# A change to a kernel

A Trainium2 kernel in raw Bass. Each change is traced through the code before it is run; then its result is given, and at the end why.

## The inputs

The reference program's inputs, by name, type and shape:

~~~text
x: float32 [12500, 16]
src: int32 [400000]
dst: int32 [400000]
edge_attr_8: float32 [400000, 8]
node_vec1: float32 [12500, 1]
L0_gnn_W1: float32 [16, 96]
L0_gnn_a_src1: float32 [3, 32]
L0_gnn_a_dst1: float32 [3, 32]
L0_gnn_b1: float32 [96]
L0_gnn_W2: float32 [96, 32]
L0_gnn_a_src2: float32 [1, 32]
L0_gnn_a_dst2: float32 [1, 32]
L0_gnn_b2: float32 [32]
L0_gnn_Wf: float32 [32, 16]
L0_gnn_bf: float32 [16]
L1_gnn_W1: float32 [16, 32]
L1_gnn_b1: float32 [32]
L1_gnn_gamma: float32 [32]
L1_gnn_beta: float32 [32]
L1_gnn_W2: float32 [32, 16]
L1_gnn_b2: float32 [16]
L2_gnn_W1: float32 [64, 32]
L2_gnn_b1: float32 [64]
L2_gnn_W2: float32 [16, 64]
L2_gnn_b2: float32 [16]
L3_gnn_W_msg_tp: float32 [16, 8, 16]
L3_gnn_W_msg_lin: float32 [16, 16]
L3_gnn_W_upd_tp: float32 [16, 16, 16]
L3_gnn_W_upd_lin: float32 [16, 16]
~~~

## The kernel

This version passes the check below. Parts that the changes do not touch are left out, as marked.

~~~python
import numpy as np
import concourse.bass as bass
from concourse import mybir
from contextlib import ExitStack
F32 = mybir.dt.float32
BF16 = mybir.dt.bfloat16
F16 = mybir.dt.float16
I32 = mybir.dt.int32
ALU = mybir.AluOpType
ACT = mybir.ActivationFunctionType
AX = mybir.AxisListType
P = 128
N, E = 12500, 400000
LANE = E // P
CH = 125
NCH = LANE // CH
PAIRS = NCH // 2
GRP = 5
NG = CH // GRP
DG = 4
DC = DG * GRP
SG = NG - DG
SC = SG * GRP
LS = NCH * SC
NT = 100
NP = NT * P
XT = 25
# ... lines 28 to 35 stand in the diff
MJ = -(-NT // MR)
H1, C1 = 3, 32
C2 = 32
HID = 64
DE = 8
BIG = 1e30
SELU_ALPHA, SELU_SCALE = 1.6732632423543772, 1.0507009873554805
class Chain:
    def __init__(self, eng, sem):
        self.eng, self.sem, self.n, self.base, self.starts = eng, sem, 0, [], []
    def loose(self, ins):
        self.n += 1
        ins.then_inc(self.sem, 1)
    def wait(self):
        self.eng.wait_ge(self.sem, sum(self.base[1:], self.base[0]) + self.n if self.base else self.n)
    def __call__(self, ins):
        self.loose(ins)
        self.wait()
    def enter(self, i, per):
        self.base.append(i * per)
        self.starts.append(self.n)
    def leave(self, count, per):
        assert self.n - self.starts[-1] == per, (self.n - self.starts[-1], per)
        self.n = self.starts.pop() + count * per
        self.base.pop()
def over_chunks(eng, body, chain=None, per=0):
    with eng.Fori(0, PAIRS) as j:
        if chain:
            chain.enter(j, 2 * per)
        body(2 * j, 0, j)
        body(2 * j + 1, 1, j)
        if chain:
            chain.leave(PAIRS, 2 * per)
    body(NCH - 1, 0, PAIRS)
def cols(i, n=CH):
    return bass.ds(i * n, n)
def rows(ap, lane=LANE):
    return ap[0:P * lane, :].rearrange("(p c) f -> p c f", p=P)
def bc(ap, shape, axis):
    return ap.unsqueeze(axis).to_broadcast(shape)
class Ctx:
    def __init__(self, nc, stack):
        self.nc, self.stack, self.count = nc, stack, 0
    def sb(self, name, shape, dt=F32):
        return self.stack.enter_context(self.nc.sbuf_tensor(name, shape, dt))[tuple(slice(None) for _ in shape)]
    def ps(self, name, shape, dt=F32):
        return self.stack.enter_context(self.nc.psum_tensor(name, shape, dt))[tuple(slice(None) for _ in shape)]
    def sem(self, name):
        sem = self.stack.enter_context(self.nc.semaphore(name))
        self.stack.callback(self.nc.sync.sem_clear, sem)
        return sem
    def pool_dma_sem(self, name):
        sem = self.stack.enter_context(self.nc.semaphore(name))
        self.stack.callback(self.nc.gpsimd.sem_clear, sem)
        self.stack.callback(self.nc.gpsimd.dma_reset, range(sem.num, sem.num + 1))
        return sem
    def dram(self, name, shape, dt=F32):
        return self.nc.dram_tensor(name, shape, dt).ap()
def scope(k):
    return Ctx(k.nc, k.stack.enter_context(ExitStack()))
def node_linear(k, name, src, w, out, K, M):
    groups = NT // GRP
    with ExitStack() as st:
        c = Ctx(k.nc, st)
        stage = [c.sb(f"{name}_stage{b}", [P, GRP, K]) for b in range(2)]
        tT = [c.sb(f"{name}_tT{b}", [K, GRP * P]) for b in range(2)]
        pT = [c.ps(f"{name}_pT{b}", [K, 1024]) for b in range(2)]
        pO = [c.ps(f"{name}_pO{b}", [P, 512]) for b in range(2)]
        staged, transposed, copied, product, evacuated = (
            c.sem(name + s) for s in ("_staged", "_transposed", "_copied", "_product", "_evacuated"))
        with k.nc.Block() as block:
            @block.vector
            def _(v):
                def stage_group(n, b, first=False):
                    if not first:
                        v.wait_ge(transposed, n - 1)
                    v.tensor_copy(stage[b][:, :, :], src[:, cols(n, GRP), :]).then_inc(staged, 1)
                def evacuate(n, b):
                    v.wait_ge(product, n + 1)
                    v.tensor_copy(out[:, cols(n, GRP), :],
# ... lines 116 to 118 left out
                with v.Fori(0, groups // 2 - 1) as j:
# ... lines 120 to 123 left out
                evacuate(groups - 2, 0)
                evacuate(groups - 1, 1)
            @block.scalar
            def _(a):
# ... lines 128 to 130 left out
                with a.Fori(0, groups // 2) as j:
# ... lines 132 to 134 left out
            def _(pe):
# ... lines 136 to 154 left out
                with pe.Fori(1, groups // 2 - 1) as j:
# ... lines 156 to 159 left out
                transpose(groups - 1, 1)
                multiply(groups - 2, 0)
                multiply(groups - 1, 1)
# ... lines 163 to 207 left out
def store_nodes(k, name, parts, table):
    with ExitStack() as st:
        c = Ctx(k.nc, st)
        stored = c.sem(name + "_stored")
        with k.nc.Block() as block:
            @block.sync
            def _(s):
                at = 0
                view = table[0:NP, :].rearrange("(t p) f -> p t f", p=P)
                for part in parts:
                    w = part.shape[2]
                    s.dma_start(view[:, :, at:at + w], part).then_inc(stored, 16)
# ... lines 220 to 275 left out
def mend_tables(k, name, order, first_id):
    tab = k.dram(name + "_tab", [NP, 3])
    with ExitStack() as st:
# ... lines 279 to 290 left out
        with k.nc.Block() as block:
# ... lines 292 to 297 left out
            def _(v):
# ... lines 299 to 301 left out
                ch(v.tensor_tensor(row[:, 1:2], row[:, 1:2], k.part[:, :], ALU.is_equal))
                ch(v.tensor_tensor(row[:, 1:2], row[:, 1:2], row[:, 2:3], ALU.mult))
                ch(v.tensor_scalar(spare[:, :], k.part[:, :], float(E), None, ALU.add))
# ... lines 305 to 383 left out
def setup(k, x, src, dst):
    c = k
    with ExitStack() as st:
# ... lines 387 to 393 left out
        with k.nc.Block() as block:
# ... lines 395 to 411 left out
            def _(g):
                g.iota(iota_i[:, :], pattern=[[1, P]], base=0, channel_multiplier=0).then_inc(step, 1)
                g.iota(part_i[:, :], pattern=[[0, 1]], base=0, channel_multiplier=1).then_inc(step, 1)
            @block.vector
            def _(v):
# ... lines 417 to 421 left out
                ch(v.tensor_copy(c.iota[:, :], iota_i[:, :]))
                ch(v.tensor_copy(c.part[:, :], part_i[:, :]))
                ch(v.tensor_scalar(c.ident[:, :], c.iota[:, :], c.part[:, 0:1], None, ALU.is_equal))
                ch(v.tensor_scalar(c.before[:, :], c.iota[:, :], c.part[:, 0:1], None, ALU.is_gt))
# ... lines 426 to 429 left out
                ch(v.tensor_scalar(c.earlier[:, (GRP - 1) * P:], c.iota[:, :], c.part[:, 0:1], None, ALU.is_lt))
                ch(v.memset(c.node_mask[:, :], 1.0))
                ch(v.memset(c.node_mask[:, FULL + 1:NT], 0.0))
                ch(v.tensor_scalar(c.node_mask[:, FULL:FULL + 1], c.part[:, 0:1], float(REST), None, ALU.is_lt))
# ... lines 434 to 451 left out
def order_tables(k, name, counts, order, lane_edges):
    with ExitStack() as st:
# ... lines 454 to 466 left out
        with k.nc.Block() as block:
# ... lines 468 to 472 left out
            def _(g):
                g.iota(idx[:, :], pattern=[[P, NT]], base=E, channel_multiplier=1).then_inc(iotad, 1)
            @block.vector
            def _(v):
# ... lines 477 to 488 left out
                ch(v.tensor_scalar(lane0[:, :], k.iota[:, :], float(lane_edges), float(lane_edges), ALU.mult, ALU.add))
# ... lines 490 to 512 left out
def scan_chunk(v, ch, data, keep, carry, F, op=ALU.mult, op1=ALU.add, at=0):
# ... lines 514 to 517 left out
def histograms(k, c, name):
# ... lines 519 to 537 left out
    def vector(v, ch, i, q):
        at = bass.ds(i * CH + q * GRP, GRP)
        v.wait_ge(used, i * NG + q + 1)
        for o, (lo, hi) in enumerate(digits_of):
            v.tensor_tensor(oh_lo[o][:, :, :], bc(lo[:, at], [P, GRP, P], 2),
                            bc(k.iota[:, :], [P, GRP, P], 1), ALU.is_equal).then_inc(ready, 1)
            v.tensor_tensor(oh_hi[o][:, :, :], bc(hi[:, at], [P, GRP, NT], 2),
                            bc(k.iota[:, 0:NT], [P, GRP, NT], 1), ALU.is_equal).then_inc(ready, 1)
# ... lines 546 to 564 left out
class Side:
    def __init__(self, vector, tensor, steps, ranges, vector_first=None, vector_last=None, tensor_first=None,
# ... lines 567 to 569 left out
        self.groups = sum(end - start for start, end, _ in ranges)
# ... lines 571 to 584 left out
def gat_gather(k, name, table, F, heads, edges, maxes, carry, side):
    FX = F - heads
    with ExitStack() as st:
# ... lines 588 to 592 left out
        side = side(k, c, name + "h")
# ... lines 594 to 597 left out
        with k.nc.Block() as block:
# ... lines 599 to 603 left out
            def _(v):
                ch = Chain(v, step)
                ch(v.memset(carry[:, 0:heads], -BIG))
                side.vector_first(v)
                def chunk(i, b, j):
                    side.vector_groups(v, ch, i)
# ... lines 610 to 618 left out
                over_chunks(v, chunk, ch, 1 + heads + side.groups * side.steps)
                side.vector_last(v)
            @block.tensor
            def _(pe):
                side.tensor_first(pe)
                over_chunks(pe, lambda i, b, j: side.tensor_groups(pe, i))
            @block.scalar
            def _(a):
                side.scalar(a)
# ... lines 628 to 639 left out
def gat_weigh(k, name, F, heads, edges, scans, first, carry):
    FX = F - heads
# ... lines 642 to 654 left out
            def _(s):
                for b in range(2):
                    s.sem_inc(stored[b], 16)
                def load(i, b):
                    s.dma_start(G[b][:, :, :],
                                edges.rearrange("p (c f) -> p c f", f=F)[:, cols(i), :]).then_inc(loaded[b], 16)
                    s.dma_start(X[b][:, :, :],
                                rows(table_view(k, 2 * heads, E))[:, cols(i), :]).then_inc(loaded[b], 16)
                def chunk(i, b, j, more):
                    s.wait_ge(scanned, i + 1)
                    s.dma_start(rows(scans)[:, cols(i), :], W[b][:, :, :]).then_inc(stored[b], 16)
                    if more:
                        load(i + 2, b)
                load(0, 0)
                load(1, 1)
                with s.Fori(0, PAIRS - 1) as j:
                    chunk(2 * j, 0, j, True)
                    chunk(2 * j + 1, 1, j, True)
                chunk(NCH - 3, 0, PAIRS - 1, True)
                chunk(NCH - 2, 1, PAIRS - 1, False)
                chunk(NCH - 1, 0, PAIRS, False)
                s.wait_ge(stored[0], 16 * (PAIRS + 2))
                s.wait_ge(stored[1], 16 * (PAIRS + 1))
            @block.vector
            def _(v):
                ch = Chain(v, step)
                ch(v.memset(carry[:, 0:FO], 0.0))
                def chunk(i, b, j):
                    keep = k.keep_d[:, cols(i)]
                    v.wait_ge(loaded[b], (j + 1) * 32)
                    ch(v.tensor_scalar(begin[:, :], keep, -1.0, 1.0, ALU.mult, ALU.add))
                    ch(v.tensor_tensor(X[b][:, :, :], X[b][:, :, :], bc(begin[:, :], [P, CH, 2 * heads], 2),
                                       ALU.mult))
                    scan_chunk(v, ch, X[b], keep, first, 2 * heads)
                    ch(v.tensor_tensor(e1[:, :, :], G[b][:, :, FX:F], X[b][:, :, 0:heads], ALU.add))
                    ch(v.scalar_tensor_tensor(out=e1[:, :, :], in0=e1[:, :, :], scalar=0.2, in1=e1[:, :, :],
                                              op0=ALU.mult, op1=ALU.max))
                    v.wait_ge(stored[b], (j + 1) * 16)
                    v.tensor_tensor(W[b][:, :, heads * FX:FO], e1[:, :, :], X[b][:, :, heads:2 * heads],
                                    ALU.subtract).then_inc(logits, 1)
                    v.wait_ge(probs, i + 1)
                    for h in range(heads):
                        ch.loose(v.tensor_tensor(W[b][:, :, h * FX:(h + 1) * FX], G[b][:, :, 0:FX],
                                                 bc(W[b][:, :, heads * FX + h], [P, CH, FX], 2), ALU.mult))
                    ch.wait()
                    for f in range(FO):
                        ch.loose(v.tensor_tensor_scan(W[b][:, :, f], keep, W[b][:, :, f], carry[:, f:f + 1],
                                                      ALU.mult, ALU.add))
                    ch.wait()
                    v.tensor_copy(carry[:, 0:FO], W[b][:, CH - 1, :]).then_inc(scanned, 1)
                    v.wait_ge(scanned, i + 1)
                over_chunks(v, chunk, ch, 5 + 3 * heads + FO)
            @block.scalar
            def _(a):
                def chunk(i, b, j):
                    a.wait_ge(logits, i + 1)
                    a.activation(W[b][:, :, heads * FX:FO], W[b][:, :, heads * FX:FO], ACT.Exp).then_inc(probs, 1)
                over_chunks(a, chunk)
def gcn_gather(k, name, table, values, left, scans, carry, side):
    with ExitStack() as st:
        c = Ctx(k.nc, st)
        G = [c.sb(f"{name}_G{b}", [P, CH, D]) for b in range(2)]
        stage = [c.sb(f"{name}_stage{b}", [P, PCH], I32) for b in range(2)]
        staged = [c.sem(f"{name}_staged{b}") for b in range(2)]
        got = [c.pool_dma_sem(f"{name}_got{b}") for b in range(2)]
        stored = [c.sem(f"{name}_stored{b}") for b in range(2)]
        scanned, step = c.sem(name + "_scanned"), c.sem(name + "_step")
        side = side(k, c, name + "h")
        match = Match(k, c, name + "m", left)
        with k.nc.Block() as block:
            @block.gpsimd
            def _(g):
                over_chunks(g, lambda i, b, j: gather_column_loop(
                    g, k, i, j, b, table, G, stage, staged, stored, 16, got, k.src_i, PCH))
            @block.vector
            def _(v):
                ch = Chain(v, step)
                ch(v.memset(carry[:, 0:D], 0.0))
                match.vector_first(v, ch, values)
                side.vector_first(v)
# ... lines 735 to 741 stand in the diff
                            match.heat(v, i, m + 1)
                        if m < side.groups:
                            side.vector(v, ch, i, side.ranges[0][0] + m)
                        if 1 <= m <= NB:
                            match.empty(v, G[b], i, m - 1)
                    v.wait_ge(match.emptied, (i + 1) * NB + 2)
                    v.wait_ge(got[b], (j + 1) * (16 * PCH))
                    for f in range(D):
                        ch.loose(v.tensor_tensor_scan(G[b][:, :, f], k.keep_d[:, cols(i)], G[b][:, :, f],
                                                      carry[:, f:f + 1], ALU.mult, ALU.add))
                    ch.wait()
                    v.tensor_copy(carry[:, 0:D], G[b][:, CH - 1, :]).then_inc(scanned, 1)
                    v.wait_ge(scanned, i + 1)
                over_chunks(v, chunk, ch, D + side.groups * side.steps)
                side.vector_last(v)
            @block.tensor
            def _(pe):
# ... lines 759 to 765 stand in the diff
                            match.multiply(pe, i, m)
                        if 1 <= m <= NB:
                            match.collapse(pe, i, m - 1)
                        if m < side.groups:
                            side.tensor(pe, i, side.ranges[0][0] + m, False)
                over_chunks(pe, chunk)
            @block.scalar
            def _(a):
                side.scalar(a)
            @block.sync
            def _(s):
                for b in range(2):
                    s.sem_inc(stored[b], 16)
                def chunk(i, b, more=True):
                    if more:
                        for m in range(NB):
                            match.reload(s, i, m)
                    s.wait_ge(scanned, i + 1)
                    s.dma_start(rows(scans)[:, cols(i), :], G[b][:, :, :]).then_inc(stored[b], 16)
                for m in range(NB):
                    match.load(s, 0, m)
                with s.Fori(0, PAIRS) as j:
                    chunk(2 * j, 0)
                    chunk(2 * j + 1, 1)
                chunk(NCH - 1, 0, False)
                s.wait_ge(stored[0], 16 * (PAIRS + 2))
                s.wait_ge(stored[1], 16 * (PAIRS + 1))
def count_in_group(k, c, name):
    pB = c.ps(name + "_pB", [P, 1024])
    junk = [c.sb(f"{name}_junk{g}", [P, (g + 1) * P]) for g in range(GRP)]
    src_f = c.sb(name + "_src_f", [P, GRP])
    rowed, used = c.sem(name + "_rowed"), c.sem(name + "_used")
    def vector(v, ch, i, q):
        at = bass.ds(i * CH + q * GRP, GRP)
        ch(v.tensor_copy(src_f[:, :], k.src_i[:, at]))
        n = i * SG + (q - DG)
        v.wait_ge(rowed, n + 1)
        for g in range(GRP):
            ins = v.scalar_tensor_tensor(out=junk[g][:, :], in0=pB[:, 0:(g + 1) * P],
                                         scalar=src_f[:, g:g + 1], in1=k.earlier[:, (GRP - 1 - g) * P:],
                                         op0=ALU.is_equal, op1=ALU.mult, accum_out=k.cnt5[:, g:g + 1])
            ch.loose(ins)
        ch.wait()
        v.tensor_copy(k.rank[:, at], k.cnt5[:, :]).then_inc(used, 1)
        v.wait_ge(used, n + 2)
    def tensor(pe, i, q, direct):
        pe.wait_ge(used, i * SG + (q - DG) + 1)
        for g in range(GRP):
            at = bass.ds(i * CH + q * GRP + g, 1)
            pe.matmul(pB[:, g * P:(g + 1) * P], k.src_lo[:, at].to_broadcast([P, P]), k.ident_b[:, :],
                      start=True, stop=False)
            mm = pe.matmul(pB[:, g * P:(g + 1) * P], k.src_hi[:, at].to_broadcast([P, P]), k.ident128_b[:, :],
                           start=False, stop=True)
        mm.then_inc(rowed, 1)
    return Side(vector, tensor, 1 + GRP, [(DG, NG, False)], tensor_first=lambda pe: pe.sem_inc(used, 1))
def count_before_group(k, c, name, q0, groups, table_in):
    pB = c.ps(name + "_pB", [P, 1024])
    pT = c.ps(name + "_pT", [P, 512])
    pR = c.ps(name + "_pR", [P, 512])
    table = k.free_place
    oh_lo = c.sb(name + "_oh_lo", [P, GRP, P], BF16)
    oh_hi = c.sb(name + "_oh_hi", [P, GRP, NT], BF16)
    loT = c.sb(name + "_loT", [P, GRP, P])
    prod = c.sb(name + "_prod", [P, GRP, NT])
    r5 = c.sb(name + "_r5", [P, GRP])
    rowed, hot, hotT, looked, added, copied, ranked = (
        c.sem(name + s) for s in ("_rowed", "_hot", "_hotT", "_looked", "_added", "_copied", "_ranked"))
    def vector(v, ch, i, q):
        n = i * groups + (q - q0)
        at = bass.ds(i * CH + q * GRP, GRP)
        v.wait_ge(added, n + 1)
        v.tensor_tensor(oh_lo[:, :, :], bc(k.src_lo[:, at], [P, GRP, P], 2), bc(k.iota[:, :], [P, GRP, P], 1),
                        ALU.is_equal).then_inc(hot, 1)
        ch(v.tensor_tensor(oh_hi[:, :, :], bc(k.src_hi[:, at], [P, GRP, NT], 2),
                           bc(k.iota[:, 0:NT], [P, GRP, NT], 1), ALU.is_equal))
        v.wait_ge(rowed, n + 1)
        v.tensor_scalar(loT[:, :, :], pB[:, 0:GRP * P].rearrange("p (g q) -> p g q", g=GRP), k.part[:, 0:1], None,
                        ALU.is_equal).then_inc(hotT, 1)
        v.wait_ge(looked, n + 1)
        ch(v.tensor_tensor(prod[:, :, :], pR[:, 0:GRP * NT].rearrange("p (g t) -> p g t", g=GRP), oh_hi[:, :, :],
# ... lines 846 to 858 left out
    def tensor(pe, i, q, direct):
        n = i * groups + (q - q0)
# ... lines 861 to 863 left out
            mm = pe.matmul(pR[:, g * NT:(g + 1) * NT], loT[:, g, :], table[:, :], start=True, stop=True)
        mm.then_inc(looked, 1)
        for g in range(GRP):
            mm = pe.matmul(pT[:, 0:NT], oh_lo[:, g, :], oh_hi[:, g, :], start=False, stop=True,
                           skip_group_check=True)
        mm.then_inc(added, 1)
    def scalar(a):
        with a.Fori(0, NCH * groups + 1) as n:
            a.wait_ge(added, n + 1)
            a.activation(table[:, :], pT[:, 0:NT], ACT.Copy).then_inc(copied, 1)
    return Side(vector, tensor, 3, [(q0, q0 + groups, False)], tensor_first=tensor_first, scalar=scalar,
                tensor_rows=tensor_rows)
def scatter_column_loop(g, k, i, j, b, view, M, stage, staged, ready, sent, parts=1):
    g.tensor_copy(stage[b][:, :], k.rank[:, bass.ds(i * CH + DC, SC)]).then_inc(staged[b], 1)
    g.wait_ge(staged[b], j + 1)
    for t in range(SC):
        if parts == 1 and t == 0 or parts > 1 and t % GRP == 0:
            g.wait_ge(ready, i + 1 if parts == 1 else i * NG + (DG + t // GRP + 1))
            g.nop(nofuse=True)
        g.indirect_dma_start(out=view, in_=M[b][:, DC + t, :], in_offset=None,
                             out_offset=bass.IndirectOffsetOnAxis(ap=stage[b][:, t:t + 1], axis=0)
                             ).then_inc(sent[b], 16)
def match_rows(k, name):
    with ExitStack() as st:
        c = Ctx(k.nc, st)
        src_f = c.sb(name + "_src_f", [P, NCH, PC])
        turned = c.ps(name + "_turned", [PC, NCH * P])
        node = c.sb(name + "_node", [PC, NCH * P], I32)
        part = c.sb(name + "_part", [PC, NCH * P], I32)
        both = c.sb(name + "_both", [PC, 2, NCH * P], F16)
        staged, transposed, step, stored = (c.sem(name + s) for s in ("_staged", "_transposed", "_step", "_stored"))
        with k.nc.Block() as block:
            @block.tensor
            def _(pe):
                pe.wait_ge(staged, 1)
                for i in range(NCH):
                    mm = pe.transpose(turned[:, i * P:(i + 1) * P], src_f[:, i, :], k.ident[:, :])
                mm.then_inc(transposed, 1)
            @block.vector
            def _(v):
                ch = Chain(v, step)
                v.tensor_copy(src_f[:, :, :], k.src_i[:, :].rearrange("p (i c) -> p i c", c=CH)[:, :, PCH:CH]
                              ).then_inc(staged, 1)
                v.wait_ge(transposed, 1)
                ch(v.tensor_copy(node[:, :], turned[:, :]))
                ch(v.tensor_scalar(part[:, :], node[:, :], 7, MR - 1, ALU.logical_shift_right, ALU.bitwise_and))
                ch(v.tensor_copy(both[:, 1, :], part[:, :]))
                ch(v.tensor_scalar(part[:, :], node[:, :], 10, 7, ALU.logical_shift_right, ALU.logical_shift_left))
                ch(v.tensor_scalar(node[:, :], node[:, :], P - 1, None, ALU.bitwise_and))
                ch(v.tensor_tensor(both[:, 0, :], node[:, :], part[:, :], ALU.add))
            @block.sync
            def _(s):
                s.wait_ge(step, 6)
                for h in range(2):
                    s.dma_start(k.match[h].rearrange("i (c l) -> c i l", l=P),
                                both[:, h, :].rearrange("c (i l) -> c i l", l=P)).then_inc(stored, 16)
                s.wait_ge(stored, 32)
class Match:
    def __init__(self, k, c, name, left):
        self.k = k
        self.part = [c.sb(f"{name}_part{n}", [P, MJ * MR, D], PART_T) for n in range(PARTS)]
        self.left = left
        self.row = c.sb(name + "_row", [P, 2, PC * P], F16)
        self.hot = [c.sb(f"{name}_hot{b}", [P, MJ, BE * P], PART_T) for b in range(2)]
        self.kept = [c.sb(f"{name}_kept{b}", [P, BE * P]) for b in range(2)]
        self.first = c.sb(name + "_first", [P, MJ])
        self.slot = c.sb(name + "_slot", [P, 1])
        self.slots = c.sb(name + "_slots", [P, MR])
        self.fold = c.sb(name + "_fold", [P, D])
        self.acc = [c.ps(f"{name}_acc{b}", [P, 512]) for b in range(2)]
        self.out = c.ps(name + "_out", [P, 512])
        self.rows_in = [c.sem(f"{name}_rows_in{m}") for m in range(NB)]
        self.split, self.heated, self.multiplied, self.masked, self.folded, self.emptied = (
            c.sem(name + s) for s in ("_split", "_heated", "_multiplied", "_masked", "_folded", "_emptied"))
    def vector_first(self, v, ch, values):
        k = self.k
        ch(v.tensor_scalar(self.first[:, :], k.iota[:, 0:MJ], float(P), k.part[:, 0:1], ALU.mult, ALU.add))
        grid = k.ident[:, :].rearrange("p (r f) -> p r f", f=D)
        ch(v.tensor_reduce(self.fold[:, :], grid.rearrange("p r f -> p f r"), axis=AX.X, op=ALU.add))
        ch(v.tensor_reduce(self.slots[:, :], grid, axis=AX.X, op=ALU.add))
# ... lines 944 to 950 stand in the diff
            ch(v.tensor_tensor(self.left[:, :, :], self.left[:, :, :], part[:, 0:NT, :], ALU.subtract))
        v.tensor_copy(self.part[PARTS - 1][:, 0:NT, :], self.left[:, :, :]).then_inc(self.split, 1)
        v.sem_inc(self.masked, 2)
        v.sem_inc(self.emptied, 2)
    def tensor_first(self, pe):
        pe.sem_inc(self.multiplied, 2)
        pe.sem_inc(self.folded, 2)
        pe.wait_ge(self.split, 1)
    def load(self, s, i, m):
        at = slice(m * BE * P, (m + 1) * BE * P)
        for h in range(2):
            s.dma_start(self.row[:, h, at],
                        self.k.match[h][bass.ds(i, 1), at].to_broadcast([P, BE * P])).then_inc(self.rows_in[m], 16)
    def reload(self, s, i, m):
        s.wait_ge(self.masked, i * NB + m + 3)
        self.load(s, i + 1, m)
    def heat(self, v, i, m):
        v.wait_ge(self.rows_in[m], i * 32 + 32)
        v.wait_ge(self.multiplied, i * NB + m + 1)
        for j in range(MJ):
            v.tensor_scalar(self.hot[m % 2][:, j, :], self.row[:, 0, m * BE * P:(m + 1) * BE * P],
                            self.first[:, j:j + 1], None, ALU.is_equal).then_inc(self.heated, 1)
    def multiply(self, pe, i, m):
        n = i * NB + m
        pe.wait_ge(self.heated, n * MJ + MJ)
        pe.wait_ge(self.masked, n + 1)
        for j in range(MJ):
            for part in range(PARTS):
                mm = pe.matmul(self.acc[m % 2][:, :],
                               self.part[part][:, j * MR:(j + 1) * MR, :].rearrange("p r f -> p (r f)"),
                               self.hot[m % 2][:, j, :], start=j == 0 and part == 0,
                               stop=j == MJ - 1 and part == PARTS - 1)
        mm.then_inc(self.multiplied, 1)
    def mask(self, v, i, m):
        n = i * NB + m
        v.wait_ge(self.multiplied, n + 3)
        v.wait_ge(self.folded, n + 1)
        v.scalar_tensor_tensor(out=self.kept[m % 2][:, :], in0=self.row[:, 1, m * BE * P:(m + 1) * BE * P],
                               scalar=self.slot[:, 0:1], in1=self.acc[m % 2][:, :],
                               op0=ALU.is_equal, op1=ALU.mult).then_inc(self.masked, 1)
    def collapse(self, pe, i, m):
        n = i * NB + m
        pe.wait_ge(self.masked, n + 3)
        pe.wait_ge(self.emptied, n + 1)
        at = (m % 2) * 256
        for e in range(BE):
            mm = pe.matmul(self.out[:, at + e * D:at + (e + 1) * D], self.kept[m % 2][:, e * P:(e + 1) * P],
                           self.fold[:, :], start=True, stop=True)
        mm.then_inc(self.folded, 1)
    def empty(self, v, G, i, m):
        n = i * NB + m
        v.wait_ge(self.folded, n + 3)
        at = (m % 2) * 256
        v.tensor_copy(G[:, PCH + m * BE:PCH + (m + 1) * BE, :],
                      self.out[:, at:at + BE * D].rearrange("p (e f) -> p e f", f=D)).then_inc(self.emptied, 1)
class DirectSums:
    BANKS = 4
    def __init__(self, c, name, wide):
        self.wide = wide
        self.oh_lo = [c.sb(f"{name}_ohl{b}", [P, P]) for b in range(2)]
        self.oh_hi = [c.sb(f"{name}_ohh{b}", [P, NT]) for b in range(2)]
        self.acc = c.ps(name + "_acc", [P, self.BANKS, 512])
        self.made, self.added, self.hot, self.out_sem = (
            c.sem(name + s) for s in ("_made", "_added", "_hot", "_outs"))
        self.w = NT // self.BANKS
    def vector_first(self, v):
        for b in range(2):
            v.memset(self.wide[b][:, :, :], 0.0).then_inc(self.hot, 1)
            v.memset(self.oh_lo[b][:, :], 0.0).then_inc(self.hot, 1)
        v.wait_ge(self.hot, 4)
    def tensor_first(self, pe):
        pe.wait_ge(self.hot, 4)
        for b in range(2):
            self.products(pe, b, b == 0)
    def products(self, pe, b, start):
        for q in range(self.BANKS):
            mm = pe.matmul(self.acc[:, q, 0:self.w * D], self.oh_lo[b][:, :],
                           self.wide[b][:, q * self.w:(q + 1) * self.w, :].rearrange("p t d -> p (t d)"),
                           start=start, stop=True, skip_group_check=True)
        mm.then_inc(self.added, 1)
    def vector(self, v, k, M, i, d, b):
# ... lines 1032 to 1034 left out
        v.tensor_tensor(self.oh_lo[b][:, :], k.iota[:, :], k.src_lo[:, at].to_broadcast([P, P]),
                        ALU.is_equal).then_inc(self.made, 1)
        v.tensor_tensor(self.oh_hi[b][:, :], k.iota[:, 0:NT], k.src_hi[:, at].to_broadcast([P, NT]),
# ... lines 1038 to 1052 left out
def sheaf_edges(k, name, table, scans, messages, first, carry, w1, b1, w2, b2, direct, wide):
    F = D + 1
    with ExitStack() as st:
# ... lines 1056 to 1087 left out
        with k.nc.Block() as block:
# ... lines 1089 to 1107 left out
            def _(v):
# ... lines 1109 to 1113 left out
                def take_off(out, y, n, part):
                    ch(v.tensor_tensor(T[:, :, 1, :], V[:, :, n, :], bc(part, [P, CH, D], 2), ALU.mult))
# ... lines 1116 to 1484 left out
def program(nc, x, src, dst, attr, w, out):
    with ExitStack() as st:
# ... lines 1487 to 1490 left out
        k.iota = k.sb("iota", [P, P])
        k.part = k.sb("part", [P, 1])
        k.before = k.sb("before", [P, P])
# ... lines 1494 to 1510 left out
        k.match = [k.dram(f"match{h}", [NCH, PC * P], F16) for h in range(2)]
# ... lines 1512 to 1646 left out
def gat_normalise(k, name, agg, x, pself, heads, FX, c):
    tmp = c.sb(name + "_tmp", [P, NT, FX])
    inv = c.sb(name + "_inv", [P, NT, heads])
    def body(v, ch):
# ... lines 1651 to 1654 left out
        for h in range(heads):
            part = agg[:, :, h * FX:(h + 1) * FX]
            ch(v.tensor_tensor(tmp[:, :, :], x, bc(pself[:, :, h], [P, NT, FX], 2), ALU.mult))
            ch(v.tensor_tensor(part, part, tmp[:, :, :], ALU.add))
            ch(v.tensor_tensor(part, part, bc(inv[:, :, h], [P, NT, FX], 2), ALU.mult))
# ... lines 1660 to 1710 left out
def gcn(k, w, carry, y, scan16, tab16, tab16b):
    nc = k.nc
    HG = 32
    with ExitStack() as st:
# ... lines 1715 to 1728 left out
        def aggregate(name, values, table, side):
# ... lines 1730 to 1732 left out
            gcn_gather(k, name + "c", table, xs[:, :, :], agg, scan16, carry, side)
# ... lines 1734 to 1754 left out
def batch_norm_relu(k, name, h, b1, gamma, beta, HG):
    with ExitStack() as st:
        c = Ctx(k.nc, st)
        t = c.sb(name + "_t", [P, NT, HG])
        part = c.sb(name + "_part", [P, HG])
# ... lines 1760 to 1764 left out
        with k.nc.Block() as block:
            @block.tensor
            def _(pe):
                for n in range(2):
                    pe.wait_ge(ready, n + 1)
                    pe.matmul(pS[:, n * HG:(n + 1) * HG], k.ones[:, :], part[:, :],
# ... lines 1771 to 1776 left out
            def _(v):
# ... lines 1778 to 1780 left out
                v.tensor_reduce(part[:, :], t[:, :, :].rearrange("p t f -> p f t"), axis=AX.X,
# ... lines 1782 to 1787 left out
                v.tensor_reduce(part[:, :], t[:, :, :].rearrange("p t f -> p f t"), axis=AX.X,
# ... lines 1789 to 1927 left out
~~~

## The check

Each version is built for the chip and then run in the instruction-level simulator with its race detector on. The run must end, and the outputs must be finite and agree with the reference within bounds. A version can fail by a data race, a semaphore race, a deadlock, NaN or inf, wrong values, a read of memory that it has not written, or a refusal by the build. The simulator fills memory that was never written with NaN and refuses most reads of bytes that still belong to an earlier tile. The race detector takes semaphore waits and drains, with what follows from them, as order. Queue order serves between TensorE's matmuls and transposes, except in the row-tile case below; on another engine it does not order a compute instruction's write after an earlier compute instruction's read, whatever the distance. It also counts as data races, when nothing orders them, two engines on one PSUM bank and 32-partition quadrant, reads included; two matmuls from different row tiles of one tiling mode into one bank and quadrant; and two Pool instructions in which different Q7 cores both read or both write the same 16 partitions, the cores being counted from each operand's start partition. A wait on an engine's compute instruction covers its earlier compute instructions. Most reads of SBUF or PSUM bytes last written under another tensor's name are refused, padding included.

## Change 1, to the kernel above

~~~diff
--- before.py
+++ after.py
@@ -28,8 +28,8 @@
 FULL, REST = N // P, N % P
 D = 16
 BE = 4
-PC = 32
-PARTS, PART_T = 3, BF16
+PC = 40
+PARTS, PART_T = 2, mybir.dt.float32r
 NB = PC // BE
 PCH = CH - PC
 MR = P // D
@@ -735,7 +735,7 @@
                 def chunk(i, b, j):
                     match.heat(v, i, 0)
                     v.wait_ge(stored[b], (j + 1) * 16)
-                    for m in range(max(NB, side.groups)):
+                    for m in range(max(NB + 1, side.groups)):
                         if 1 <= m <= NB:
                             match.mask(v, i, m - 1)
                         if m + 1 < NB:
@@ -759,7 +759,7 @@
                 match.tensor_first(pe)
                 side.tensor_first(pe)
                 def chunk(i, b, j):
-                    for m in range(max(NB, side.groups)):
+                    for m in range(max(NB + 1, side.groups)):
                         if m < side.groups:
                             side.tensor_rows(pe, i, side.ranges[0][0] + m)
                         if m < NB:
@@ -944,7 +944,7 @@
         ch(v.tensor_tensor(self.slots[:, :], self.slots[:, :], k.iota[:, 0:MR], ALU.mult))
         ch(v.tensor_reduce(self.slot[:, :], self.slots[:, :], axis=AX.X, op=ALU.add))
         for part in self.part:
-            ch(v.memset(part[:, NT:, :], 0.0))
+            ch(v.tensor_scalar(part[:, NT:, :].rearrange("p r f -> p (r f)"), k.iota[:, 0:(MJ * MR - NT) * D], 0.0, None, ALU.mult))
         ch(v.tensor_copy(self.left[:, :, :], values))
         for part in self.part[0:PARTS - 1]:
             ch(v.tensor_copy(part[:, 0:NT, :], self.left[:, :, :]))
~~~

### Trace

1. The diff in order.
 - `PC` 32→40: `NB` 8→10, `PCH` 93→85; touches `row`, `rows_in`, `k.match`, `stage`, `match_rows`.
 - `PARTS, PART_T` 3 BF16→2 float32r: `part`, `hot`, matmul operands.
 - Vector loop bound becomes `max(NB + 1, side.groups)`; the tensor loop gets the same bound.
 - The pad memset of `part[:, NT:, :]` becomes a `tensor_scalar` from `k.iota` times 0.0.

2. Shapes. `MR`=8, `MJ`=13, so `part` is [128,104,16]. `PCH`+`PC`=85+40=125. `empty` at m=9 writes columns 85+36..125, the end of G. `LANE`=3125 and `NCH`=25 stand.

3. `match_rows`: `turned` is [40, 3200] fp32, 12800 bytes, under 16 KiB. Each transpose fills 512 bytes, four per bank, so none crosses a bank. Source [128,40] gives output [40,128]. Both the DRAM row and the SBUF side are 40*128 long. The largest node code is (12<<7)+127=1663, exact in fp16 below 2048.

4. Does `NB`=10 lose the last mask? Block 9 needs m=10. `max(11, groups)` always reaches it, on both engines. With 21 groups the range is 0..20; with few groups it is 0..10. Both engines agree, so the counts match.

5. Semaphores, chunk 0. `heat(0)` needs `multiplied`≥1 and the seed is 2. `multiply(0)` needs `heated`≥13 and `masked`≥1 (seed 2). `mask(0)` needs `multiplied`≥3, met by `multiply(0)`. `collapse(0)` needs `masked`≥3; `empty(0)` needs `folded`≥3. Block 9: `mask(9)` at m=10 needs 12, that is ten multiplies; `collapse(9)` at m=10 needs `masked`≥12; `empty(9)` needs `folded`≥12. The final `emptied` wait is (i+1)*10+2=12. Chunk 12: n=120, `heated`≥1573, which is 121*13. Chunk 24, block 9: n=249, `heated`≥3250=250*13.

6. Do the double buffers keep parity across chunks? `hot[m % 2]` uses m and `NB`=10 is even, so block 9 uses slot 1 and the next block slot 0. `heat(n)` waits for `multiply(n-2)`, `mask(n)` for `collapse(n-2)`, `multiply(n)` for `mask(n-2)`. Each guards the same slot.

7. Can `collapse(m)` write the single `out` bank while `empty(m-1)` reads it? `collapse(m)` waits for `mask(m)`, which follows `empty(m-1)` on Vector, and that wait covers earlier Vector instructions. `empty(m)` waits for all of `collapse(m)`, and `collapse(m+1)` needs a later mask. At the chunk turn the next collapse needs the next chunk's `mask(0)`, after `empty(9)`. No overlap on the bank.

8. Reload: `row` slice m is refilled after `mask(i,m)`, `masked`≥i*10+m+3. `rows_in[m]` gets 32 per chunk and `heat` asks i*32+32. Only one pair is in flight per semaphore. The last reload is i=23 loading row 24. The Sync queue waits `scanned` only afterwards, so no cycle forms.

9. New pad write: `k.iota[:, 0:64]` holds 4*16 columns, finite, written in `setup` under that name. The output is contiguous 64 elements per partition. 0..63 times 0.0 is 0, and `ch` waits on it. The data copy covers 0:NT, so all 104 rows are written before `split`.

10. Is float32r legal and accurate here? Both operands of `multiply` are float32r. N=512 fp32 outputs fill one bank. `hot` is written as float32r with exact 0 or 1. `part[0]` is the rounded value, the residue is subtracted in `left`, and `part[1]` takes it; one selected row is summed from two pieces. Even a rounding to about 12 bits each leaves over 20. `fold` and `kept` remain fp32 together. The Trainium skill gives matmul's moving limit as 128×512 for all dtypes, so the shape is allowed.

11. Space. `part` 9984→13312 bytes, `hot` 26624→53248, `row` 16384→20480, `stage` 744→680; growth is about 33 KiB. The Match and G buffers now take about 107 KiB. The persistent tensors of `program` and the rest of `gcn` are left out, so the total against 208 KiB cannot be formed. PSUM with `count_before_group`: 2+1 for Match, 2+1+1 for the side, 7 banks, unchanged.

12. Gather: `got` waits 16*85 per visit, and the helper takes `PCH` as argument; its body is left out.

13. Weighing: counts, parity and operands hold. The riskiest access is the float32r pad and operand path, closed by the `tensor_scalar` producer and its `ch` wait. What remains open is SBUF room after 33 KiB more, a build refusal if short. The forecast is a pass.

Verdict before the run: it passes the check (chance of passing: 74 in 100).

### Result

The version passed the check. It also gave the right result on a Trainium2 chip.

## Why change 1 passed

A near version deadlocked:

~~~text
DeadlockException: Deadlock detected!
simulate(): machine quiescent with 6 timeline(s) still parked — deadlock:
  Core 0: DVE waits for an instruction of its own.
  The program has branches, so an instruction said to be still to come may never run.
  Core 0: DVE is stuck at I-14956 (RegisterAlu, just before kernel.py:750): c2cm_emptied (Sem205) is 11 and must be >= 12. DVE I-14538 (TensorCopy, kernel.py:1004) adds 1 on each pass of its loop, and DVE is stuck in that loop at I-14956; 26 more instructions would add to it.
[cut]
~~~

From that version to this one:

~~~diff
--- before.py
+++ after.py
@@ -736,5 +736,5 @@
                     match.heat(v, i, 0)
                     v.wait_ge(stored[b], (j + 1) * 16)
-                    for m in range(max(NB, side.groups)):
+                    for m in range(max(NB + 1, side.groups)):
                         if 1 <= m <= NB:
                             match.mask(v, i, m - 1)
@@ -760,5 +760,5 @@
                 side.tensor_first(pe)
                 def chunk(i, b, j):
-                    for m in range(max(NB, side.groups)):
+                    for m in range(max(NB + 1, side.groups)):
                         if m < side.groups:
                             side.tensor_rows(pe, i, side.ranges[0][0] + m)
~~~

The most fragile place is the tail of the one-block delay. Block 9 is masked, collapsed and emptied at m=10, and `max(NB + 1, side.groups)` always reaches m=10 when `NB` is 10.

The near version ran `range(max(NB, side.groups))` on both engines. The message shows `c2cm_emptied` at 11 when it must be 12. The seed `v.sem_inc(self.emptied, 2)` plus nine calls of `empty` (m=1 to 9) gives 11, while `(i + 1) * NB + 2` is 12 in chunk 0. The missing increment is block 9's: the loop ends at m=9, so `empty` for block 9 is never issued, and the only increments left belong to later chunks, behind the wait on the same engine. So DVE waits for an instruction of its own. The Tensor loop likewise never issued `collapse` for block 9.

In the passing kernel `NB` was 8, so m=8 had to be reached by `side.groups` being at least 9. The near hang shows that this side has at most 10 groups, so 9 or 10 (an inference; the side's ranges are not printed). With 21 groups the old bound would have sufficed.

The rule comes from the code and the message: a loop that handles block m-1 needs NB+1 trips. The other counts hold: `heated` is 3250 at the last block, and the pads are written before `split`.

The trace in hindsight. Step 4 decided it: `max(11, groups)` reaches m=10 on both engines, and step 5 gives the matching 12 for `emptied`. Step 11 is false in one figure: "now take about 107 KiB". `part`, `hot`, `row`, `kept` and G come to 107136 bytes, and with the small tiles about 107288, which is about 104.8 KiB. Its growth of about 33 KiB is right (33984 bytes). The build settles the open space total and the legality of the float32r operands. Step 10's "about 12 bits each" is a guess that no page supports; the check and the chip result settle only that accuracy sufficed. Steps 11 and 12 rested on left-out lines, as they say.

To carry over. When a change raises the block count of a loop that handles block m-1 on trip m, check that the bound reaches NB even for the smallest companion count. A larger companion bound may have supplied the extra trip before.
